# A change to a kernel

A Trainium2 kernel in raw Bass. Each change is traced through the code before it is run; then its result is given, and at the end why.

## The inputs

From the reference program:

~~~python
kernel_name = 'mk_recurrent_d1_jaxref_r4_da2846'
_drawn_inputs = setup_inputs
def setup_inputs(seed: int=0):
    np.random.seed(seed)
    _w = jnp.asarray
    def _L0_attn_setup():
        import jax, jax.numpy as jnp
        import numpy as np
        D_IN = 512
        D_OUT = 512
        NUM_HEADS = 16
        HEAD_DIM = D_OUT // NUM_HEADS
        BLOCK_SIZE = 512
        BATCH = 4
        key = jax.random.key(seed)
        k_x, k_q, k_k, k_v, k_o = jax.random.split(key, 5)
        scale = 1.0 / np.sqrt(D_IN)
        return {'x': jax.random.normal(k_x, (BATCH, BLOCK_SIZE, D_IN), dtype=jnp.float32), 'Wq': jax.random.normal(k_q, (D_OUT, D_IN), dtype=jnp.float32) * scale, 'Wk': jax.random.normal(k_k, (D_OUT, D_IN), dtype=jnp.float32) * scale, 'Wv': jax.random.normal(k_v, (D_OUT, D_IN), dtype=jnp.float32) * scale, 'Wo': jax.random.normal(k_o, (D_OUT, D_OUT), dtype=jnp.float32) * scale}
    _L0_attn_in = _L0_attn_setup()
    def _L0_ffn_setup():
        import jax, jax.numpy as jnp
        import numpy as np
        B, S, D, H = (4, 512, 512, 2048)
        def fwht(x):
            orig_shape = x.shape
            n = orig_shape[-1]
            x = x.reshape(-1, n)
            h = 1
            while h < n:
                xb = x.reshape(-1, n // (2 * h), 2, h)
                a = xb[:, :, 0, :]
                b = xb[:, :, 1, :]
                x = jnp.stack([a + b, a - b], axis=2).reshape(-1, n)
                h *= 2
            scale = jnp.asarray(1.0 / np.sqrt(n), dtype=x.dtype)
            return (x * scale).reshape(orig_shape)
        key = jax.random.key(seed)
        kx, k1, k2, k3 = jax.random.split(key, 4)
        x = jax.random.normal(kx, (B, S, D), dtype=jnp.float32)
        W1 = jax.random.normal(k1, (H, D), dtype=jnp.float32) * (1.0 / np.sqrt(D))
        W2 = jax.random.normal(k2, (D, H), dtype=jnp.float32) * (1.0 / np.sqrt(H))
        W3 = jax.random.normal(k3, (H, D), dtype=jnp.float32) * (1.0 / np.sqrt(D))
        return {'x': x, 'W1': W1, 'W2': W2, 'W3': W3}
    _L0_ffn_in = _L0_ffn_setup()
    _d = {'L0_attn_x': _L0_attn_in['x'], 'L0_attn_Wq': _L0_attn_in['Wq'], 'L0_attn_Wk': _L0_attn_in['Wk'], 'L0_attn_Wv': _L0_attn_in['Wv'], 'L0_attn_Wo': _L0_attn_in['Wo'], 'L0_ffn_W1': _L0_ffn_in['W1'], 'L0_ffn_W2': _L0_ffn_in['W2'], 'L0_ffn_W3': _L0_ffn_in['W3']}
    _x0 = _d['L0_attn_x']
    _d['L0_attn_x'] = jax.random.normal(jax.random.fold_in(jax.random.key(seed), 1), (2, 1024, 512), dtype=_x0.dtype)
    del _x0
    return _d
def setup_inputs(seed=0):
    import zlib
    import numpy as np
    out = dict(_drawn_inputs(seed))
    spreads = {}
    factors = {}
    for name, (base, spread) in spreads.items():
        noise = np.random.default_rng([zlib.crc32(name.encode()), seed]).standard_normal(out[name].shape)
        drawn = base * np.exp(spread * noise) if base else spread * noise
        out[name] = jnp.asarray(drawn.astype(out[name].dtype))
    for name, factor in factors.items():
        out[name] = (out[name] * factor).astype(out[name].dtype)
    return out
~~~

## The kernel

This version passes the check below. Parts that the changes do not touch are left out, as marked.

~~~python
import concourse.bass as bass
from concourse import mybir
from contextlib import ExitStack
import itertools
F32 = mybir.dt.float32
F32R = mybir.dt.float32r
F16 = mybir.dt.float16
BF16 = mybir.dt.bfloat16
ALU = mybir.AluOpType
ACT = mybir.ActivationFunctionType
AX = mybir.AxisListType
P = 128
B, S, D = 2, 1024, 512
HID = 2048
NH, DH = 16, 32
KT = D // P
JT = HID // P
NT = S // P
W = 512
NC = S // W
TPC = W // P
SCALE = float(DH) ** -0.5
# ... lines 23 to 33 left out
NS = len(STEPS)
# ... lines 35 to 42 left out
MT_AT = 7
# ... lines 44 to 48 left out
SQUARES_AT, W13_AT = 5, 2
# ... lines 50 to 59 left out
FFN_SHARE = [4, 5, 4, 3, 5, 3, 4, 4, 4, 3, 5, 4]
X_PARTS = [(0, 1), (1, 2), (2, 3), (3, 4), (4, 6), (6, 8)]
# ... lines 62 to 68 stand in the diff
NORM_AT = [(1, 0), (2, 0)]
FFN_ALL = NH * GROUPS * GMM
# ... lines 71 to 76 left out
def ffn_slot(i):
    return next(g for g in range(-1, SLOTS + DRAIN) if ffn_upto(g) > i)
def build(nc, x, wq, wk, wv, wo, w1w3, w2, hadamard, out):
    qk_parts = nc.dram_tensor("qk_parts", [4, D, S], F32R, kind="Internal").ap()
    w2b_dram = nc.dram_tensor("w2_butterflied", [JT, P, D], F32, kind="Internal").ap()
    g_dram = nc.dram_tensor("w2_transformed", [2, P, JT, D], F32R, kind="Internal").ap()
    ctx = ExitStack()
    with ctx:
        def sb(name, shape, dt, stack=ctx):
            return stack.enter_context(nc.sbuf_tensor(name, shape, dt))
        def bank(name, banks=1):
            return ctx.enter_context(nc.psum_tensor(name, [P, banks, W], F32))
        def sem(name):
            return ctx.enter_context(nc.semaphore(name))
        ident = sb("ident", [P, P], F32)
        had_r = sb("had_r", [P, P], F32R)
        v_scale = sb("v_scale", [P, D], F32)
        v_unscale = sb("v_unscale", [P, KT], F32)
        causal = sb("causal", [P, S], BF16)
        with ExitStack() as r:
            wv_raw = sb("wv_raw", [P, KT, D], F32, r)
# ... lines 98 to 104 stand in the diff
        w13_ssq = sb("w13_ssq", [P, JT], F32)
        w13_pow, w13_scale, w13_half, w13_unscale = (
            sb(n, [P, JT], F32) for n in ("w13_pow", "w13_scale", "w13_half", "w13_unscale"))
        with ExitStack() as r:
            hidden = sb("hidden", [P, JT, S], F32, r)
        w_hi = [sb(f"w{m}_hi", [P, KT, D], F32R) for m in range(3)]
        w_lo = [sb(f"w{m}_lo", [P, KT, D], F32R) for m in range(3)]
        wht_in = [sb(f"wht_in{i}", [P, JT, P], F32) for i in range(2)]
        with ExitStack() as r:
            xb = sb("xb", [P, NT, D], F32, r)
        with ExitStack() as r:
            qk_st = [sb(f"qk_st{i}", [P, 2, S], F32R, r) for i in (1, 2)]
        wo_hi = sb("wo_hi", [P, KT, D], F32R)
        wo_lo = sb("wo_lo", [P, KT, D], F32R)
        with ExitStack() as r:
            widths = [min(W, (c + 1) * W - k * P) for c, k in STEPS]
# ... lines 121 to 126 left out
            w13_hi0 = sb("w13_hi0", [P, 2, D], F16, r)
            w13_lo0 = sb("w13_lo0", [P, 2, D], F16, r)
# ... lines 129 to 132 left out
            qk_lo3 = sb("qk_lo3", [P, W], F32R, r)
            sb("room_before_x", [P, 2 * D - 2 * NT - 3 * P - W], F32, r)
# ... lines 135 to 141 left out
            w13_hi = [w13_hi0, sb("w13_hi1", [P, 2, D], F16, r)]
            w13_lo = [w13_lo0, sb("w13_lo1", [P, 2, D], F16, r)]
            expd = [*stage, sb("expd3", [P, W], F32, r)]
            scan = sb("scan", [P, 2, D], F32, r)
# ... lines 146 to 162 left out
        M = bank("m", 2)
        X = bank("xs")
        O = bank("o")
        const_ready = sem("const_ready")
        had_in = sem("had_in")
        phase_done = sem("phase_done")
        x_loaded = [sem(f"x_loaded{i}") for i in range(len(X_PARTS))]
        weight_in = [sem(f"weight_in{i}") for i in range(5)]
        w2_in = [sem(f"w2_in{i}") for i in range(5)]
        split_hi, split_lo = sem("split_hi"), sem("split_lo")
        stats_done, mv_done, var_done, sqrt_done, newton = (
            sem(n) for n in ("stats_done", "mv_done", "var_done", "sqrt_done", "newton"))
        xn_done, xt_ps, xt_hi_done, xt_lo_done = (
            sem(n) for n in ("xn_done", "xt_ps", "xt_hi_done", "xt_lo_done"))
        proj_ps, proj_hi_done, proj_lo_done = (sem(n) for n in ("proj_ps", "proj_hi_done", "proj_lo_done"))
        wv_in, wv_abs, bound_ps, v_scale_step, unscale_ps, unscale_done = (
            sem(n) for n in ("wv_in", "wv_abs", "bound_ps", "v_scale_step", "unscale_ps", "unscale_done"))
        wv_scaled, wv_hi_done, wv_lo_done = sem("wv_scaled"), sem("wv_hi_done"), sem("wv_lo_done")
        wo_in, wo_hi_done, wo_lo_done = sem("wo_in"), sem("wo_hi_done"), sem("wo_lo_done")
        qk_stored = [sem(f"qk_stored{i}") for i in range(NB)]
        wht_loaded = [sem(f"wht_loaded{i}") for i in range(2)]
        wht_step, wht_stored = sem("wht_step"), sem("wht_stored")
        ones_ready, ssq_ready = sem("ones_ready"), sem("ssq_ready")
        stack_in = [sem(f"stack_in{i}") for i in range(3)]
        max_ps, max_done, mt_ps, m_hi_done, m_lo_done, m_in = (
            sem(n) for n in ("max_ps", "max_done", "mt_ps", "m_hi_done", "m_lo_done", "m_in"))
        scores_ps, exp_done, mask_done, p_hi_done, p_lo_done, pv_done = (
            sem(n) for n in ("scores_ps", "exp_done", "mask_done", "p_hi_done", "p_lo_done", "pv_done"))
        max_begun, mask_begun = sem("max_begun"), sem("mask_begun")
        o_copied, rden_done, sum_done, ctx_done = (
            sem(n) for n in ("o_copied", "rden_done", "sum_done", "ctx_done"))
        x16_hi_done, x16_lo_done = sem("x16_hi_done"), sem("x16_lo_done")
        w13_scaled, w13_sum, w13_sum_ps, w13_scale_step, scan_in = sem("w13_scaled"), sem("w13_sum"), sem("w13_sum_ps"), sem("w13_scale_step"), sem("scan_in")
        w13_in, w13_hi_done, w13_lo_done = sem("w13_in"), sem("w13_hi_done"), sem("w13_lo_done")
        ffn_ps, tanh_done, gate_done, hidden_done = (
            sem(n) for n in ("ffn_ps", "tanh_done", "gate_done", "hidden_done"))
        ct_ps, ct_hi_done, ct_lo_done, attn_ps, attn_done = (
            sem(n) for n in ("ct_ps", "ct_hi_done", "ct_lo_done", "attn_ps", "attn_done"))
        w2_hi, w2_lo = ([v[:].rearrange("p k c -> p (k c)")[:, i * D:(i + 1) * D] for i in range(2)]
                        for v in (h_hi[1], h_lo[1]))
        had_ready, w2_hi_done, w2_lo_done = sem("had_ready"), sem("w2_hi_done"), sem("w2_lo_done")
        had_ps, g_hi_done, g_lo_done, g_stored = (
            sem(n) for n in ("had_ps", "g_hi_done", "g_lo_done", "g_stored"))
        g_in = [sem(f"g_in{i}") for i in range(2)]
        h_hi_done = [sem(f"h_hi_done{i}") for i in range(2)]
        h_lo_done = [sem(f"h_lo_done{i}") for i in range(2)]
        h_used = [sem(f"h_used{i}") for i in range(2)]
        silu_t, silu_s = sem("silu_t"), sem("silu_s")
        silu_a = [sem(f"silu_a{i}") for i in range(2)]
        x_again = [sem(f"x_again{i}") for i in range(2)]
        y_done = [sem(f"y_done{i}") for i in range(2)]
        y_stored = [sem(f"y_stored{i}") for i in range(2)]
        block = ctx.enter_context(nc.Block())
# ... lines 216 to 222 stand in the diff
            for s in counters:
                e.sem_inc(s, 1)
# ... lines 225 to 231 left out
        QK_GROUPS = ([(c, m, o) for c in range(NC - 1) for m in range(2) for o in range(KT)]
                     + [(NC - 1, m, o) for o in range(KT) for m in range(2)])
        NQK = len(QK_GROUPS)
        NG = NQK + NT
        FIRST_HEAD_GROUP = NQK - 2 * KT + 1
        FIRST_STACK = FIRST_HEAD_GROUP + 2
        def group_bank(g):
            return (F[0], O if g < NQK else SB[0], X if g < NQK else O, F[1])[g % 4][:, 0, :]
# ... lines 240 to 250 stand in the diff
            need, end = max(c * W, k * P), (c + 1) * W
            return min(need, end - 2 * P), need, end
        def max_parts(t):
            half = (t + 1) * P // 2
            if t >= TPC:
                return M[:].rearrange("p b w -> p (b w)")[:, W - half:W + half], [(0, half), (half, 2 * half)]
            return X[:, 0, 0:(t + 1) * P], [(0, (t + 1) * P)]
        def ct_bank(t):
            return (X[:, 0, :], M[:, 1, :])[t] if t < 2 else SB[t % 2][:, 0, :]
        def had_bank(a):
            return (X, O)[a % 2][:, 0, :]
# ... lines 262 to 267 left out
        def load_stack(sp, n):
            for part, of in enumerate((slice(0, 3, 2), slice(0, 4, 3), slice(1, 3))):
# ... lines 270 to 274 left out
        def hidden_part(n, c):
            return hidden[:, n % NH:n % NH + 1, c * W:(c + 1) * W]
# ... lines 277 to 287 left out
        MT_PLAN = {NS * (j - 1) + MT_AT: j for j in range(1, NH)}
# ... lines 289 to 295 left out
        def _(sp):
            begin_at_one(sp, *y_stored)
            def load_weight(b, i):
                if i >= 5:
                    sp.wait_ge(split_lo, split_no(b, i) - 4)
# ... lines 301 to 326 left out
            def project(b):
                for i in range(5 if b == 0 else NQ - 1, NQ):
# ... lines 329 to 331 left out
                sp.dma_start(wv_raw[:], wv.rearrange("(k p) d -> p k d", p=P)).then_inc(wv_in, 16)
                if b == 0:
                    load_slab(1)
                for g, (c, m, o) in enumerate(QK_GROUPS):
                    sp.wait_ge(proj_lo_done, b * NG + g + 1)
                    for part, src in enumerate((qk_hi, qk_lo)):
                        sp.dma_start(qk_parts[2 * m + part, o * P:(o + 1) * P, c * W:(c + 1) * W].bitcast(F32),
                                     src[g % NB][:].bitcast(F32)).then_inc(qk_stored[g % NB], 16)
# ... lines 340 to 350 stand in the diff
                            sp.wait_ge(qk_stored[i], (b * (NQK // NB) + (FIRST_HEAD_GROUP - i) // NB + 1) * QK_STORES)
                        if b > 0:
# ... lines 353 to 355 left out
                        load_stack(sp, b * NH + 1)
                for i in range(NB):
# ... lines 358 to 363 stand in the diff
                if n % NH == 0:
                    sp.wait_ge(split_lo, split_no(n // NH, 5))
                sp.dma_start(w13[:], w1w3[n % NH]).then_inc(w13_in, 16)
# ... lines 367 to 371 left out
            def heads(b):
                n0 = b * NH
                for j in range(NH):
                    n = n0 + j
# ... lines 376 to 384 stand in the diff
                    if b == 0 and j == LAST_SLAB_AT - 1:
                        store_slab(2)
                        load_slab(3)
                    if b == 0 and j == LAST_SLAB_AT + 8:
                        store_slab(D // P - 1)
                sp.wait_ge(w13_lo_done, 4 * (n0 + NH))
                for half in range(2):
                    after(sp, wo_lo_done, b * KT + 2 * half if half else 0)
                    sp.dma_start(w13[:], wo[half * 2 * P:(half + 1) * 2 * P, :].rearrange("(k p) d -> p k d", p=P)
                                 ).then_inc(wo_in, 16)
                sp.wait_ge(p_lo_done, (n0 + NH) * NS)
                if b == 0:
                    sp.wait_ge(wht_stored, D // P * 16)
# ... lines 398 to 402 left out
            def load_w2b(a):
                sp.dma_start(raw[a % 5], w2b_dram[a]).then_inc(w2_in[a % 5], 16)
# ... lines 405 to 455 left out
        def _(pool):
# ... lines 457 to 464 left out
            def slab_step(s, st, half, part):
# ... lines 466 to 475 left out
                if st == 0:
                    pool.wait_ge(wht_loaded[s % 2], (s // 2 + 1) * 16)
                    if s == D // P - 1:
# ... lines 479 to 483 left out
                if n > 1:
                    at = (slice(None), slice(part * n // 2, (part + 1) * n // 2))
                    o, a, c = dv[at][:, :, half, :], sv[at][:, :, 0, :], sv[at][:, :, 1, :]
                else:
                    at = slice(part * h * P // 2, (part + 1) * h * P // 2)
                    o, a, c = dv[:, :, half, at], sv[:, :, 0, at], sv[:, :, 1, at]
                pool.tensor_tensor(o, a, c, ALU.subtract if half else ALU.add).then_inc(wht_step, 1)
            def transform_slab(s, stages=4):
                for st in range(stages):
# ... lines 493 to 499 left out
                pool.affine_select(out=e, in_=e, compare_op=ALU.is_ge, fill=0.0, base=0, pattern=[[1, P]],
                                   channel_multiplier=-1).then_inc(mask_done, 1)
# ... lines 502 to 508 stand in the diff
                pool.tensor_tensor(w13_lo[n % 2][at], w13[at], w13_hi[n % 2][at], ALU.subtract
                                   ).then_inc(w13_lo_done, 1)
# ... lines 511 to 524 left out
            def heads(b):
                for j in range(NH):
# ... lines 527 to 531 left out
                    if j + 1 < NH:
                        for piece in range(4):
                            pool.wait_ge(exp_done, n * NS + 4 + piece)
                            w13_low(n + 1, piece)
# ... lines 536 to 547 left out
            for b in range(B):
# ... lines 549 to 551 left out
                if b == 0:
                    pool.memset(ones_r[:].bitcast(F32), 1.0).then_inc(ones_ready, 1)
                    pool.memset(w13_ssq[:], 0.0).then_inc(ssq_ready, 1)
# ... lines 555 to 564 left out
        def _(act):
            def split_weight(b, i):
                act.wait_ge(weight_in[i % 5], weights_loaded(b, i))
                act.activation(w_hi[i // KT][:, i % KT, :], raw[i % 5], ACT.Copy).then_inc(split_hi, 1)
            def split_wv(b, kt):
                act.wait_ge(wv_scaled, b * KT + kt + 1)
                act.activation(w_hi[2][:, kt, :], wv_raw[:, kt, :], ACT.Copy).then_inc(wv_hi_done, 1)
# ... lines 572 to 575 left out
            def xt(b, t):
# ... lines 577 to 579 left out
                act.activation(xt_hi[:, :, t * P:(t + 1) * P], xt_bank(t).rearrange("p (k c) -> p k c", k=KT),
                               ACT.Copy).then_inc(xt_hi_done, 1)
            def x16(b, t):
                act.wait_ge(xt_lo_done, b * NT + t + 1)
                act.activation(x16_hi[:, :, t * P:(t + 1) * P], xt_bank(t).rearrange("p (k c) -> p k c", k=KT),
                               ACT.Copy, scale=X_TOP).then_inc(x16_hi_done, 1)
            def project(b):
                def qk(g):
                    act.wait_ge(proj_ps, b * NG + g + 1)
                    if b > 0 or g >= NB:
                        act.wait_ge(qk_stored[g % NB], (b * NQK + g) // NB * QK_STORES)
                    act.activation(qk_hi[g % NB][:], group_bank(g), ACT.Copy,
                                   scale=SCALE if QK_GROUPS[g][1] == 0 else 1.0).then_inc(proj_hi_done, 1)
# ... lines 593 to 599 left out
                for g in range(NQK):
# ... lines 601 to 606 left out
                    for t in XT_AFTER.get(g, ()):
                        xt(b, t)
                    if g - 1 in WV_AT:
                        for kt in WV_AT[g - 1]:
# ... lines 611 to 619 stand in the diff
                for t in range(NT):
                    g = NQK + t
# ... lines 622 to 629 stand in the diff
                act.wait_ge(scores_ps, q + 1)
                after(act, p_lo_done, q - NE + 1)
                act.activation(expd[q % NE][:, 0:end - need], SB[q % 2][:, 0, need - start:end - start],
                               ACT.Exp).then_inc(exp_done, 1)
            def probs_hi(q):
# ... lines 635 to 640 left out
                act.activation(p_hi[s][:], expd[q % NE][:, 0:end - need], ACT.Copy
                               ).then_inc(p_hi_done, 1)
            def copy_o(n, c):
                act.wait_ge(pv_done, n * NS + (NS if c else TPC))
                after(act, ctx_done, (n - 1) * NC + c + 1)
                act.activation(o_sb[c][:], O[:, 0, 0:TPC * VN].rearrange("p (t v) -> p t v", v=VN), ACT.Copy
                               ).then_inc(o_copied, 1)
            def tanh(n, c):
                act.wait_ge(ffn_ps, n * GROUPS + 2 * c + 1)
                if n == 3 * KT and c == 0:
                    act.wait_ge(wht_step, D // P * 16)
                if n == 3 * KT + 2 and c == 0:
                    act.wait_ge(wht_stored, D // P * 16)
                after(act, w13_scale_step, scale_steps(n) if n < NH else 0)
                act.activation(hidden_part(n, c), F[0][:], ACT.Tanh, scale=w13_half[:, n % NH:n % NH + 1]).then_inc(tanh_done, 1)
            def w13_squares(n):
                if n == 0:
                    act.wait_ge(w13_in, 16)
# ... lines 659 to 677 stand in the diff
                n0 = b * NH
                act.preload_act_table(ACT.Exp)
                act.wait_ge(split_lo, split_no(b, NQ))
                for i in range(NB):
                    act.wait_ge(qk_stored[i], (b + 1) * (NQK // NB) * QK_STORES)
                for g in range(SLOTS + DRAIN):
# ... lines 684 to 690 left out
                    if 1 <= g <= SLOTS:
                        probs_hi(n0 * NS + g - 1)
# ... lines 693 to 700 stand in the diff
                        maxima_hi(n0 + MT_PLAN[g - 1])
                    if 0 <= g - SLOTS - CT_AT - 1 < 2:
                        ct_high(b, g - SLOTS - CT_AT - 1)
            def ct_high(b, t):
# ... lines 705 to 707 left out
                act.activation(ct_hi[t % 2][:], ct_bank(t).rearrange("p (k c) -> p k c", k=KT),
                               ACT.Copy).then_inc(ct_hi_done, 1)
            def tail(b):
                def hidden_hi(t, halves=(0, 1)):
                    for i in halves:
                        act.wait_ge(h_used[i], 1 + t + b * NT)
                        act.activation(h_hi[i][:], hidden[:, i * (JT // 2):(i + 1) * (JT // 2), bass.ds(t * P, P)],
                                       ACT.Copy).then_inc(h_hi_done[i], 1)
                def w2_high(a):
# ... lines 717 to 719 left out
                    act.activation(w2_hi[a % 2], raw[a % 5], ACT.Copy).then_inc(w2_hi_done, 1)
                def attn_copy(t):
                    act.wait_ge(attn_ps, b * NT + t + 1)
                    act.activation(ctx_nat[:, t, :], M[:, t % 2, :], ACT.Copy).then_inc(attn_done, 1)
# ... lines 724 to 743 left out
                def gate(tp, i):
                    act.wait_ge(h_used[1], 1 + tp * 2 + (i + 1 + b * NT))
                    act.wait_ge(y_stored[i], 1 + (tp + b * NT // 2) * 16)
                    act.activation(y[i][:], F[i][:, 0, :], ACT.Tanh, scale=0.5).then_inc(silu_t, 1)
# ... lines 748 to 770 left out
        def _(dve):
            begin_at_one(dve, *silu_a)
            def split_weight(b, i):
                dve.wait_ge(split_hi, split_no(b, i) + 1)
                hi, lo = w_hi[i // KT], w_lo[i // KT]
                dve.tensor_tensor(lo[:, i % KT, :], raw[i % 5], hi[:, i % KT, :].bitcast(F32),
                                  ALU.subtract).then_inc(split_lo, 1)
# ... lines 778 to 796 left out
            def scale_wv(b, kt):
                dve.wait_ge(v_scale_step, 2)
                dve.wait_ge(wv_in, (b + 1) * 16)
                dve.tensor_tensor(wv_raw[:, kt, :], wv_raw[:, kt, :], v_scale[:], ALU.mult).then_inc(wv_scaled, 1)
            def split_wv(b, kt):
                dve.wait_ge(wv_hi_done, b * KT + kt + 1)
                dve.tensor_tensor(w_lo[2][:, kt, :], wv_raw[:, kt, :], w_hi[2][:, kt, :].bitcast(F32),
                                  ALU.subtract).then_inc(wv_lo_done, 1)
# ... lines 805 to 810 left out
            def normalise(b, half):
                tiles, c = range(half * TPC, (half + 1) * TPC), slice(half * TPC, (half + 1) * TPC)
                n = 2 * b + half
                for t in tiles:
# ... lines 815 to 827 left out
                for t in tiles:
                    dve.tensor_scalar(xb[:, t, :], xb[:, t, :], mv[:, t, 0:1], rstd[:, t:t + 1],
                                      ALU.subtract, ALU.mult).then_inc(xn_done, 1)
            def xt(b, t):
                dve.wait_ge(xt_hi_done, b * NT + t + 1)
                at = (slice(None), slice(None), slice(t * P, (t + 1) * P))
                dve.tensor_tensor(xt_lo[at], xt_bank(t).rearrange("p (k c) -> p k c", k=KT),
                                  xt_hi[at].bitcast(F32), ALU.subtract).then_inc(xt_lo_done, 1)
            def x16(b, t):
                dve.wait_ge(x16_hi_done, x16_no(b, t))
                at = (slice(None), slice(None), slice(t * P, (t + 1) * P))
                dve.scalar_tensor_tensor(x16_lo[at], xt_bank(t).rearrange("p (k c) -> p k c", k=KT), X_TOP,
# ... lines 840 to 858 stand in the diff
                def qk(g):
                    dve.wait_ge(proj_hi_done, b * NG + g + 1)
                    ps, hi = group_bank(g), qk_hi[g % NB][:].bitcast(F32)
                    dve.scalar_tensor_tensor(qk_lo[g % NB][:], ps, SCALE if QK_GROUPS[g][1] == 0 else 1.0, hi,
                                             ALU.mult, ALU.subtract).then_inc(proj_lo_done, 1)
# ... lines 864 to 871 left out
                for g in range(NQK):
# ... lines 873 to 877 left out
                        normalise(b, 1)
                    for t in XT_AFTER.get(g, ()):
# ... lines 880 to 887 stand in the diff
                                wv_absolute(kt)
                        if g == BOUND_AFTER:
                            scale_of_v(0)
                            scale_of_v(1)
                        if g == NQK - 1:
# ... lines 893 to 899 left out
                for t in range(NT):
                    heads_of = lambda v: v.rearrange("p (h d) -> p h d", h=NH)
                    for r in MAX_BEFORE.get(t, []):
                        maxima(b * NH, r)
                    g = NQK + t
# ... lines 905 to 910 stand in the diff
                    if t == MT_BEFORE - 1:
                        maxima_lo(b * NH)
                for r in range(FIRST_MAX_AT.count(None)):
                    maxima(b * NH + 1, r)
            def maxima(n, r):
                t = MAX_ORDER[r]
                width = (t + 1) * P
# ... lines 918 to 920 left out
                dve.tensor_tensor_reduce(out=bank, in0=bank,
                                         in1=causal[:, S - width:S], scale=1.0, scalar=LOWEST, op0=ALU.add,
                                         op1=ALU.max, accum_out=mx[n % 2][:, t:t + 1]).then_inc(max_done, 1)
            def maxima_lo(n):
                dve.wait_ge(m_hi_done, n + 1)
                dve.scalar_tensor_tensor(m_lo[:], X[0:NT, 0, 0:P], -1.0, m_hi[:].bitcast(F32), ALU.mult,
# ... lines 927 to 933 left out
            def split_wo(b, kt):
# ... lines 935 to 937 left out
                dve.tensor_scalar(wo_hi[:, kt, :], w13[:, kt % 2, :], v_unscale[:, kt:kt + 1], None, ALU.mult
                                  ).then_inc(wo_hi_done, 1)
                dve.wait_ge(wo_hi_done, b * KT + kt + 1)
                dve.scalar_tensor_tensor(wo_lo[:, kt, :], w13[:, kt % 2, :], v_unscale[:, kt:kt + 1],
# ... lines 942 to 950 left out
            def hide(n, c):
                dve.wait_ge(gate_done, n * NC + c + 1)
                dve.wait_ge(ffn_ps, n * GROUPS + 2 * c + 2)
                after(dve, w13_scale_step, scale_steps(n) if n < NH else 0)
                dve.scalar_tensor_tensor(hidden_part(n, c), hidden_part(n, c), w13_unscale[:, n % NH:n % NH + 1],
                                         F[1][:], ALU.mult, ALU.mult).then_inc(hidden_done, 1)
            def heads(b):
                n0 = b * NH
                for g in range(SLOTS + DRAIN):
                    j, s = divmod(g, NS)
                    for jm, r in MAX_PLAN.get(g - 1, []):
# ... lines 962 to 968 left out
                    for jf, c, m in GROUP_PLAN.get(g - 1, []):
# ... lines 970 to 972 left out
                            hide(n0 + jf, c)
                    if g - 1 in WO_PLAN:
# ... lines 975 to 982 stand in the diff
                dve.wait_ge(ct_hi_done, b * NT + t + 1)
                dve.tensor_tensor(ct_lo[t % 2][:], ct_bank(t).rearrange("p (k c) -> p k c", k=KT),
                                  ct_hi[t % 2][:].bitcast(F32), ALU.subtract).then_inc(ct_lo_done, 1)
            def tail(b):
# ... lines 987 to 992 left out
                def w2_low(a):
# ... lines 994 to 996 left out
                    dve.tensor_tensor(w2_lo[a % 2], raw[a % 5], w2_hi[a % 2].bitcast(F32), ALU.subtract
# ... lines 998 to 1052 left out
        def _(pe):
# ... lines 1054 to 1069 left out
            def project(b):
                def first_groups():
                    def products(g, p):
                        r = QK_GROUPS[g][2]
                        w, v = (w_hi, w_hi, w_lo)[p][0], (xt_hi, xt_lo, xt_hi)[p]
                        for kt in range(KT):
                            if g == 0 and p == 0:
                                pe.wait_ge(split_hi, split_no(b, kt) + 1)
                            if g == 0 and p == 2:
                                pe.wait_ge(split_lo, split_no(b, kt) + 1)
# ... lines 1080 to 1092 left out
                def group(g):
                    if g >= 4:
                        pe.wait_ge(proj_lo_done, b * NG + g - 3)
                    elif b > 0 and g == 3:
                        pe.wait_ge(silu_a[1], 1 + b * (NT // 2))
                    o = group_bank(g)
                    if g < NQK:
                        c, m, r = QK_GROUPS[g]
                        pe.wait_ge(xt_lo_done, b * NT + (c + 1) * TPC)
                        pe.wait_ge(split_lo, split_no(b, (m + 1) * KT))
                    else:
                        t, m = g - NQK, 2
                        pe.wait_ge(wv_lo_done, (b + 1) * KT)
                    for kt in range(KT):
                        if g < NQK:
                            a = [w[m][:, kt, r * P:(r + 1) * P] for w in (w_hi, w_lo)]
                            v = [xt[:, kt, c * W:(c + 1) * W] for xt in (xt_hi, xt_lo)]
# ... lines 1110 to 1120 left out
                for g in range(2, NG):
                    if g - NQK in MAX_BEFORE:
                        pe.wait_ge(proj_lo_done, b * NG + NQK)
                        pe.wait_ge(unscale_done, 1)
                        for r in MAX_BEFORE[g - NQK]:
                            maxima(b * NH, r)
                    if g - NQK == MT_BEFORE:
                        transpose_maxima(b * NH)
                    group(g)
                    for t in XT_AFTER.get(g, ()):
                        transpose_xn(b, t)
                    if b == 0 and g == BOUND_AFTER:
# ... lines 1133 to 1139 stand in the diff
                pe.wait_ge(proj_lo_done, (b + 1) * NG - 3)
                ffn(b * NH, 0, FFN_PRE)
            def bound_of_v():
# ... lines 1143 to 1145 left out
                for kt in range(KT):
                    pe.wait_ge(wv_abs, kt + 1)
                    pe.matmul(M[:, 0, :], ones_r[:], w_lo[2][:, kt, :], start=kt == 0, stop=kt == KT - 1
                              ).then_inc(bound_ps, 1)
            def transpose_v_scale():
                pe.wait_ge(v_scale_step, 2)
                pe.wait_ge(x16_lo_done, x16_no(0, 7))
                for kt in range(KT):
# ... lines 1154 to 1160 stand in the diff
                t, q, k = MAX_ORDER[r], q_st[n % NH % 3], k_st[n % NH % 3]
                if r == 0:
                    pe.wait_ge(stack_in[n % NH % 3], stacks_loaded(n))
                if r == 1:
# ... lines 1165 to 1172 stand in the diff
                                   start=True, stop=True)
                mm.then_inc(max_ps, 1)
            def transpose_maxima(n):
                pe.wait_ge(max_done, (n + 1) * NT)
                pe.transpose(X[0:NT, 0, 0:P], mx[n % 2][:], ident[:]).then_inc(mt_ps, 1)
# ... lines 1178 to 1186 left out
            def context(q):
# ... lines 1188 to 1190 left out
                if s == 0 and n % NH == 0:
                    pe.wait_ge(proj_lo_done, (n // NH + 1) * NG)
# ... lines 1193 to 1204 left out
            def ffn(n, first, end):
                for i in range(first, end):
# ... lines 1207 to 1211 left out
                    if g == 1 and k == 0 and n % NH == 0:
                        pe.wait_ge(proj_lo_done, (n // NH + 1) * NG)
                    if k == 0:
                        after(pe, hidden_done if m else gate_done, n * NC + c)
                    w = (w13_hi, w13_hi, w13_lo)[p][n % 2][:, m, kt * P:(kt + 1) * P]
                    v = (x16_hi, x16_lo, x16_hi)[p][:, kt, c * W:(c + 1) * W]
# ... lines 1218 to 1220 left out
            def heads(b):
                n0 = b * NH
                pe.wait_ge(ones_ready, 4 * (b + 1) + 1)
                pe.wait_ge(proj_lo_done, (b + 1) * NG - 2)
# ... lines 1225 to 1230 left out
                for g in range(SLOTS + DRAIN):
# ... lines 1232 to 1237 left out
                    for jm, r in MAX_PLAN.get(g, []):
# ... lines 1239 to 1241 left out
                    for first, end in CTX_PLAN.get(g, []):
                        for q in range(first, end):
# ... lines 1244 to 1251 stand in the diff
                        pe.wait_ge(max_done, (n0 + NH) * NT)
                        pe.wait_ge(m_lo_done, n0 + NH)
# ... lines 1254 to 1323 left out
def kernel(L0_attn_x, L0_attn_Wq, L0_attn_Wk, L0_attn_Wv, L0_attn_Wo, L0_ffn_W1, L0_ffn_W2, L0_ffn_W3):
# ... lines 1325 to 1327 left out
    def tiles(w):
# ... lines 1329 to 1339 left out
        "w1w3": np.ascontiguousarray(np.stack([tiles(L0_ffn_W1), tiles(L0_ffn_W3)], axis=2)),
# ... lines 1341 to 1350 left out
~~~

## The check

Each version is built for the chip and then run in the instruction-level simulator with its race detector on. The run must end, and the outputs must be finite and agree with the reference within bounds. A version can fail by a data race, a semaphore race, a deadlock, NaN or inf, wrong values, a read of memory that it has not written, or a refusal by the build. The simulator fills memory that was never written with NaN and refuses most reads of bytes that still belong to an earlier tile. The race detector takes semaphore waits and drains, with what follows from them, as order. Queue order serves between TensorE's matmuls and transposes, except in the row-tile case below; on another engine it does not order a compute instruction's write after an earlier compute instruction's read, whatever the distance. It also counts as data races, when nothing orders them, two engines on one PSUM bank and 32-partition quadrant, reads included; two matmuls from different row tiles of one tiling mode into one bank and quadrant; and two Pool instructions in which different Q7 cores both read or both write the same 16 partitions, the cores being counted from each operand's start partition. A wait on an engine's compute instruction covers its earlier compute instructions. Most reads of SBUF or PSUM bytes last written under another tensor's name are refused, padding included.

## Change 1, to the kernel above

~~~diff
--- before.py
+++ after.py
@@ -62,7 +62,10 @@
 XT_AFTER = {4: (4,), 5: (5,), 6: (6, 7)}
 X16_AFTER = {2: (0,), 3: (1,), 4: (2, 3), 7: (6, 7), 8: (4,), 9: (5,)}
 X16_ORDER = [t for g in sorted(X16_AFTER) for t in X16_AFTER[g]]
-SQUARES_AFTER, SUM_AFTER = (2 * KT, 3 * KT), 3 * KT + 1
+SCAN_AFTER = {10: (1,), 13: (2, 3)}
+SQUARES_AFTER = {8: (0,), 13: (1,)}
+SQUARES_OF_V = {4: (2,), 5: (3,)}
+SCAN_FIRST, SCAN_GROUP = 4, 3
 SPLIT_WK_AFTER, ROOT_AFTER = 1, 2
 BUSY_FIRST, BUSY_LAST = 42, 6
 STATS_AT = [(0, 1), (1, 1)]
@@ -98,7 +101,8 @@
             wht_mid = sb("wht_mid", [P, JT, P], F32, r)
         ctx_nat = sb("ctx_nat", [P, NT, D], F32)
         w13 = sb("w13", [P, 2, D], F32)
-        stage = [sb(f"stage{i}", [P, D], F32) for i in range(3)]
+        stages = sb("stages", [P, 3, D], F32)
+        stage = [stages[:, i, :] for i in range(3)]
         stats = sb("stats", [P, NT, 6], F32)
         mv = sb("mv", [P, NT, 2], F32)
         var, std, rstd, tmp = (sb(n, [P, NT], F32) for n in ("var", "std", "rstd", "tmp"))
@@ -216,7 +220,7 @@
         NQ = 2 * KT
         def split_no(b, i):
             return b * NQ + i
-        raw = [*(t[:] for t in stage), w13[:, 0, :], w13[:, 1, :]]
+        raw = [*stage, w13[:, 0, :], w13[:, 1, :]]
         def weights_loaded(b, i):
             return (b * len(range(i % 5, NQ, 5)) + i // 5 + 1) * 16
         def begin_at_one(e, *counters):
@@ -240,11 +244,17 @@
         def xt_bank(t):
             return (SB[0][:, 0, :], SB[1][:, 0, :], M[:, 0, :], M[:, 1, :])[t % 4]
         def w13_sum_bank(n):
-            return M[:, 0, W - 2:W] if n == 0 else X[:, 0, W - 1:W]
+            return X[:, 0, W - len(scan_groups[n]):W]
+        scan_groups = [range(1), range(1, SCAN_FIRST)] + [range(t, t + SCAN_GROUP) for t in range(SCAN_FIRST, NH, SCAN_GROUP)]
+        SUM_PLAN = {scan_groups[n][-1] - SCAN_FIRST: n for n in range(1, len(scan_groups))}
+        def scan_tile(t):
+            if t < SCAN_FIRST:
+                return (w13[:], stages[:, 0:2, :], wv_raw[:, 0:2, :], wv_raw[:, 2:4, :])[t]
+            return scan[:]
         def tiles_of(n):
-            return slice(0, 2) if n == 0 else slice(n, n + 1)
-        def scale_steps(n):
-            return 5 * max(n, 1)
+            return slice(scan_groups[n][0], scan_groups[n][-1] + 1)
+        def scale_steps(t):
+            return 5 * next(n + 1 for n, tiles in enumerate(scan_groups) if t in tiles)
         def x16_no(b, t):
             return b * NT + X16_ORDER.index(t) + 1
         def score_cols(c, k):
@@ -340,11 +350,10 @@
                     if b == 0 and g in SLABS:
                         step, slab = SLABS[g]
                         step(slab)
+                    if b == 0:
+                        for t in SCAN_AFTER.get(g, ()):
+                            scan_w13(t)
                     if g == KT:
-                        if b == 0:
-                            sp.wait_ge(split_lo, 5)
-                            sp.dma_start(w13[:], w1w3[1]).then_inc(scan_in, 16)
-                            sp.wait_ge(w13_sum, 1)
                         load_w13(b * NH)
                     if g == FIRST_STACK:
                         for i in range(NB):
@@ -358,6 +367,14 @@
                     sp.wait_ge(qk_stored[i], (b + 1) * (NQK // NB) * QK_STORES)
                 load_w13(b * NH + 1)
                 store_maxima(b * NH)
+            def scan_w13(t):
+                if t > SCAN_FIRST:
+                    sp.wait_ge(w13_sum, t)
+                elif t == 1:
+                    sp.wait_ge(split_lo, NQ)
+                elif t == 2:
+                    sp.wait_ge(wv_lo_done, KT)
+                sp.dma_start(scan_tile(t), w1w3[t]).then_inc(scan_in, 16)
             def load_w13(n):
                 after(sp, w13_lo_done, 4 * n)
                 after(sp, wo_lo_done, n // NH * KT)
@@ -376,9 +393,8 @@
                     if j + 2 < NH:
                         after(sp, scores_ps, n * NS)
                         load_stack(sp, n + 2)
-                        if b == 0:
-                            sp.wait_ge(w13_sum, n + 2)
-                            sp.dma_start(scan[:], w1w3[n + 2]).then_inc(scan_in, 16)
+                        if b == 0 and j + SCAN_FIRST < NH:
+                            scan_w13(j + SCAN_FIRST)
                         load_w13(n + 2)
                     if j + 1 < NH:
                         store_maxima(n + 1)
@@ -502,7 +518,7 @@
             def w13_low(n, piece):
                 pool.wait_ge(w13_hi_done, n + 1)
                 at = (slice(None), piece // 2, slice(piece % 2 * (D // 2), (piece % 2 + 1) * (D // 2)))
-                if piece % 2 == 0:
+                if piece % 2 == 0 and n % NH > 0:
                     pool.tensor_scalar(w13[:, piece // 2, :], w13[:, piece // 2, :], w13_scale[:, n % NH:n % NH + 1],
                                        None, ALU.mult).then_inc(w13_scaled, 1)
                 pool.wait_ge(w13_scaled, 2 * n + piece // 2 + 1)
@@ -611,9 +627,9 @@
                             split_wv(b, kt)
                     for t in X16_AFTER.get(g, ()):
                         x16(b, t)
-                    if b == 0 and g in SQUARES_AFTER:
-                        w13_squares(1 - SQUARES_AFTER.index(g))
-                w13_high(b * NH)
+                    if b == 0:
+                        for t in SQUARES_AFTER.get(g, ()):
+                            w13_squares(t)
                 if b == 0:
                     act.wait_ge(had_in, 16)
                     act.activation(had_r[:], had[:], ACT.Copy).then_inc(had_ready, 1)
@@ -622,8 +638,19 @@
                     act.wait_ge(proj_ps, b * NG + g + 1)
                     act.activation(vparts[:, t, :, 0:DH], group_bank(g).rearrange("p (h d) -> p h d", h=NH),
                                    ACT.Copy).then_inc(proj_hi_done, 1)
+                    if t == 1:
+                        scale_first(b * NH)
+                        w13_high(b * NH)
+                    if b == 0:
+                        for tile in SQUARES_OF_V.get(t, ()):
+                            w13_squares(tile)
                     if t == MT_BEFORE - 1:
                         maxima_hi(b * NH)
+            def scale_first(n):
+                act.wait_ge(w13_in, (n + 1) * 16)
+                act.wait_ge(w13_scale_step, scale_steps(0))
+                for m in range(2):
+                    act.activation(w13[:, m, :], w13[:, m, :], ACT.Copy, scale=w13_scale[:, 0:1]).then_inc(w13_scaled, 1)
             def exp(q):
                 c, k = STEPS[q % NS]
                 start, need, end = score_cols(c, k)
@@ -659,19 +686,23 @@
                 else:
                     act.wait_ge(scan_in, n * 16)
                 act.wait_ge(ssq_ready, 1)
-                squares, raw_tile = (w13_hi[0], w13) if n < 2 else (scan, scan)
-                act.activation(squares[:], raw_tile[:], ACT.Square, accum_out=w13_ssq[:, n:n + 1]).then_inc(w13_sum, 1)
+                act.activation(scan_tile(n) if n else w13_hi[0][:], scan_tile(n), ACT.Square,
+                               accum_out=w13_ssq[:, n:n + 1]).then_inc(w13_sum, 1)
             def w13_high(n):
                 if n < NH:
                     act.wait_ge(w13_scale_step, scale_steps(n))
                 act.wait_ge(w13_in, (n + 1) * 16)
                 after(act, ffn_ps, (n - 1) * GROUPS)
-                act.activation(w13_hi[n % 2][:], w13[:], ACT.Copy, scale=w13_scale[:, n % NH:n % NH + 1]
-                               ).then_inc(w13_hi_done, 1)
+                if n % NH == 0:
+                    act.wait_ge(w13_scaled, 2 * n + 2)
+                    act.activation(w13_hi[n % 2][:], w13[:], ACT.Copy).then_inc(w13_hi_done, 1)
+                else:
+                    act.activation(w13_hi[n % 2][:], w13[:], ACT.Copy, scale=w13_scale[:, n % NH:n % NH + 1]
+                                   ).then_inc(w13_hi_done, 1)
             def maxima_hi(n):
                 act.wait_ge(mt_ps, n + 1)
-                if 1 <= n < NH - 1:
-                    act.wait_ge(w13_sum_ps, n + 1)
+                if n - 1 in SUM_PLAN:
+                    act.wait_ge(w13_sum_ps, SUM_PLAN[n - 1] + 1)
                 after(act, m_in, n * 32)
                 act.activation(m_hi[:], X[0:NT, 0, 0:P], ACT.Copy, scale=-1.0).then_inc(m_hi_done, 1)
             def heads(b):
@@ -693,8 +724,8 @@
                     for jf, c, m in GROUP_PLAN.get(g - 1, []):
                         if m == 0:
                             tanh(n0 + jf, c)
-                    if b == 0 and s == SQUARES_AT and j + 2 < NH:
-                        w13_squares(j + 2)
+                    if b == 0 and s == SQUARES_AT and j + SCAN_FIRST < NH:
+                        w13_squares(j + SCAN_FIRST)
                     if s == W13_AT and j + 1 < NH:
                         w13_high(n0 + j + 1)
                     if g - 1 in MT_PLAN:
@@ -840,19 +871,18 @@
                                          x16_hi[at], ALU.mult, ALU.subtract).then_inc(x16_lo_done, 1)
             def scale_of_w13(n):
                 at = (slice(None), tiles_of(n))
-                first = scale_steps(n) - 5
                 power, scale = (v[at].bitcast(mybir.dt.int32) for v in (w13_pow, w13_scale))
-                dve.wait_ge(w13_sum_ps, max(n, 1))
+                dve.wait_ge(w13_sum_ps, n + 1)
                 dve.tensor_scalar(power, w13_sum_bank(n).bitcast(mybir.dt.int32), 1, 0x7F800000,
                                   ALU.logical_shift_right, ALU.bitwise_and).then_inc(w13_scale_step, 1)
-                dve.wait_ge(w13_scale_step, first + 1)
+                dve.wait_ge(w13_scale_step, 5 * n + 1)
                 dve.tensor_scalar(scale, power, 0x7F800000, 0, ALU.bitwise_xor, ALU.bitwise_or
                                   ).then_inc(w13_scale_step, 1)
                 dve.tensor_scalar(w13_half[at], w13_pow[at], 2.0 ** 49 / X_TOP, None, ALU.mult
                                   ).then_inc(w13_scale_step, 1)
                 dve.scalar_tensor_tensor(w13_unscale[at], w13_pow[at], 2.0 ** 100 / X_TOP ** 2, w13_pow[at], ALU.mult,
                                          ALU.mult).then_inc(w13_scale_step, 1)
-                dve.wait_ge(w13_scale_step, first + 2)
+                dve.wait_ge(w13_scale_step, 5 * n + 2)
                 dve.tensor_scalar(w13_scale[at], w13_scale[at], 2.0 ** -51, 2.0 ** 76, ALU.mult, ALU.min
                                   ).then_inc(w13_scale_step, 1)
             def project(b):
@@ -880,8 +910,6 @@
                         xt(b, t)
                     for t in X16_AFTER.get(g, ()):
                         x16(b, t)
-                    if b == 0 and g == SUM_AFTER:
-                        scale_of_w13(0)
                     if b == 0:
                         if g in WV_ABS_AFTER:
                             for kt in WV_ABS_AFTER[g]:
@@ -905,6 +933,8 @@
                     dve.wait_ge(proj_hi_done, b * NG + g + 1)
                     dve.tensor_tensor(vparts[:, t, :, DH:2 * DH], heads_of(group_bank(g)), vparts[:, t, :, 0:DH],
                                       ALU.subtract).then_inc(proj_lo_done, 1)
+                    if b == 0 and t == 0:
+                        scale_of_w13(0)
                     if t in ONES_AFTER:
                         dve.memset(k_st[ONES_AFTER.index(t)][STACK:STACK + 2, :].bitcast(F32), 1.0
                                    ).then_inc(ones_ready, 1)
@@ -975,8 +1005,8 @@
                         split_wo(b, WO_PLAN[g - 1])
                     if g - 1 in MT_PLAN:
                         maxima_lo(n0 + MT_PLAN[g - 1])
-                        if b == 0 and MT_PLAN[g - 1] + 1 < NH:
-                            scale_of_w13(MT_PLAN[g - 1] + 1)
+                        if b == 0 and MT_PLAN[g - 1] - 1 in SUM_PLAN:
+                            scale_of_w13(SUM_PLAN[MT_PLAN[g - 1] - 1])
                     if 0 <= g - SLOTS - CT_AT - 1 < 2:
                         ct_low(b, g - SLOTS - CT_AT - 1)
             def ct_low(b, t):
@@ -1133,7 +1163,8 @@
                         bound_of_v()
                     if b == 0 and g == 3 * KT:
                         transpose_v_scale()
-                    if b == 0 and g == SUM_AFTER:
+                    if b == 0 and g == NQK:
+                        pe.wait_ge(proj_lo_done, NQK - 1)
                         sum_of_squares(0)
                 for r in range(FIRST_MAX_AT.count(None)):
                     maxima(b * NH + 1, r)
@@ -1154,7 +1185,7 @@
                     mm = pe.transpose(M[:, 1, kt * P:(kt + 1) * P], v_scale[:, kt * P:(kt + 1) * P], ident[:])
                 mm.then_inc(unscale_ps, 1)
             def sum_of_squares(n):
-                pe.wait_ge(w13_sum, max(n, 1) + 1)
+                pe.wait_ge(w13_sum, scan_groups[n][-1] + 1)
                 pe.matmul(w13_sum_bank(n), ones_r[:].bitcast(F32), w13_ssq[:, tiles_of(n)], start=True, stop=True
                           ).then_inc(w13_sum_ps, 1)
             def maxima(n, r):
@@ -1165,8 +1196,10 @@
                     after(pe, m_lo_done, n)
                 else:
                     after(pe, max_done, n * NT + r - 1)
-                if r == 1 and 2 <= n < NH:
-                    pe.wait_ge(w13_scale_step, scale_steps(n) - 4)
+                if r == 1 and n == 0:
+                    pe.wait_ge(w13_scale_step, 1)
+                if r == 1 and n - 2 in SUM_PLAN:
+                    pe.wait_ge(w13_scale_step, 5 * SUM_PLAN[n - 2] + 1)
                 bank, parts = max_parts(t) if t else (X[:, 0, 0:2 * P], [(0, 2 * P)])
                 for at, end in parts:
                     mm = pe.matmul(bank[:, at:end], q[0:STACK, t * P:(t + 1) * P], k[0:STACK, at:end],
@@ -1244,8 +1277,8 @@
                             context(n0 * NS + q)
                     if g in MT_PLAN:
                         transpose_maxima(n0 + MT_PLAN[g])
-                        if b == 0 and MT_PLAN[g] + 1 < NH:
-                            sum_of_squares(MT_PLAN[g] + 1)
+                        if b == 0 and MT_PLAN[g] - 1 in SUM_PLAN:
+                            sum_of_squares(SUM_PLAN[MT_PLAN[g] - 1])
                     some_ffn(ffn_upto(g) - kept, ffn_upto(g))
                     if g == SLOTS + CT_AT:
                         pe.wait_ge(ctx_done, (n0 + NH - 1) * NC + 1)
~~~

### Trace

**Step 1. The hunks in order.**
1. Constants: `SCAN_AFTER`, `SQUARES_AFTER`, `SQUARES_OF_V`, `SCAN_FIRST = 4`, `SCAN_GROUP = 3` replace the old pair.
2. `stages` becomes one tensor [P, 3, D]; `stage` and the first three of `raw` are views of it.
3. `w13_sum_bank`, `scan_groups`, `SUM_PLAN`, `scan_tile`, `tiles_of`, `scale_steps`: X columns, ssq columns, semaphore counts.
4. SP `project`: `scan_w13` after groups 10 and 13; the old scan of tile 1 into `w13` and its two waits go.
5. `scan_w13`: DMA into `scan_tile(t)`, incrementing `scan_in`.
6. SP `heads`: tile j+4 instead of j+2.
7. Pool `w13_low`: no scaling for tile 0 of a batch.
8. ACT: squares moved, `scale_first` added, `w13_high` after V tile 1.
9. `w13_squares`, `w13_high`, `maxima_hi`: new targets and waits.
10. DVE `scale_of_w13`: counts by group, first call after V tile 0, later ones by `SUM_PLAN`.
11. PE: `sum_of_squares(0)` after group 16, new waits in `maxima`, `SUM_PLAN` in `heads`.

**Step 2. Numbers.**
KT = 4, NC = 2, NT = 8, so NQK = 8 + 8 = 16, NG = 24, NQ = 8. `scan_groups` is [0], [1..3], [4..6], [7..9], [10..12], [13..15]. `SUM_PLAN` maps -1 to 1 (3 - 4), 2 to 2, 5 to 3, 8 to 4, 11 to 5. Group n gives five steps, so tile 1 needs 10 and tile 15 needs 30.

**Step 3. Does the first sum have all its parts, in a free bank?**
ACT squares tile 0 after group 8 on `w13_in` 16, so `w13_sum` 1 is tile 0. PE, after group 16, has `pe.wait_ge(proj_lo_done, NQK - 1)`, that is 15, and `sum_of_squares(0)` waits `w13_sum` 1. The bank is X column 511. X was last used by group 14 (14 % 4 = 2), whose low part is increment 15. From group 16 on, `group_bank` gives SB[0], O or F there. DVE reads the sum after V tile 0 on `w13_sum_ps` 1. The bank is free and the count is right.

**Step 4. Can ACT and DVE stop each other at `scale_first`?**
After V tile 1, ACT waits `scale_steps(0)` = 5. DVE does these after tile 0's low part, which needs ACT's tile 0 high part and PE's group 16. None depends on ACT's tile 1 work. In `scale_of_w13` the waits are 5n+1 and 5n+2, matching the second and fifth instructions for n = 0. No cycle.

**Step 5. Is the in-place scaling of `w13` ordered?**
`scale_first` writes `w13` after `squares(0)` read it. The chain `w13_sum`, `w13_sum_ps`, `w13_scale_step` 5 orders the write after the read. `w13_high` then waits `w13_scaled` 2n + 2 = 2 for n = 0. Pool's `w13_low(0)` waits `w13_hi_done` 1 and `w13_scaled` 1 and 2, both met. For n = 16, `w13_in` 272 follows the load, which follows `w13_lo_done` 64, so Pool's earlier increments precede ACT's. Closed.

**Step 6. Is tile 1's landing place free?**
`scan_w13(1)` writes `stages[:, 0:2, :]`, which is raw 0 and 1. Those slots held weights 5 and 6. The line `sp.wait_ge(split_lo, NQ)` waits for all eight splits. The c = 0, m = 1 groups need these splits too, so the wait is met by group 10. The name is `stages` for all these writers. Free.

**Step 7. Is the landing place of tiles 2 and 3 free?**
They go to `wv_raw[:, 0:2, :]` and `wv_raw[:, 2:4, :]`. `scan_w13(2)` waits `wv_lo_done` KT = 4, after which the scaled `wv_raw` has been read by ACT and DVE. Tile 3 follows on the same queue, so it is issued after that wait. The memory itself is free.

**Step 8. Which increments can meet ACT's wait for tile 2?**
At group 13 the SP loop is `for t in SCAN_AFTER.get(g, ())` with t = 2, 3. For t = 3 none of the branches in `scan_w13` holds: 3 > 4 is false, and it is neither 1 nor 2. So SP issues tile 2 and at once tile 3, both `.then_inc(scan_in, 16)`.
ACT's reader for tile 2, after V tile 4, is `act.wait_ge(scan_in, n * 16)` = 32; for tile 3 after V tile 5 it is 48.
With tile 1 landed the counter is 16. Tile 2 adds 16 and tile 3 adds 16, and both are in flight together. The Trainium skill's DMA page says a DMA's parts finish independently, completion is not FIFO per issuing engine, and two DMAs in flight on one semaphore can let the earlier count be met by the later one's increments. So 32 can be reached by, for instance, 8 of tile 2 and 8 of tile 3, or wholly by tile 3.
ACT would then square `wv_raw[:, 0:2, :]` in place while tile 2 is still landing.

**Step 9. Does anything else separate the two?**
A separating line would be a wait between the two issues, or ACT waiting 48 before tile 2. `scan_w13(3)` has no wait, and `squares(2)` is called first, from `SQUARES_OF_V = {4: (2,), 5: (3,)}`. V groups on PE wait `wv_lo_done`, which is before the scan and says nothing of it. V work in between is no order. The old scheme had one tile in flight: each later tile was issued after `sp.wait_ge(w13_sum, n + 2)`. Here that holds only for t > 4. The question stays open against the change.

**Step 10. The neighbours on `scan_in`.**
Tile 1 against tile 2: taken through ACT's splits alone, SP's wait on `wv_lo_done` covers `squares(1)` only if the last `split_wv` on ACT comes after group 13's squares; `WV_AT` is left out. Tile 4 in `heads` has no wait of its own on tile 3. What `store_maxima(0)` waits for is left out, so that order is not settled here. Tile 5 waits `w13_sum` 5, meaning tile 4 was squared; from there on one tile is in flight.

**Step 11. The later sums.**
`sum_of_squares(1)` runs with key -1: `MT_PLAN[g] - 1 in SUM_PLAN` would need MT_PLAN = 0, while its values begin at 1. So the call must come from left-out lines, or from none. The same key in `maxima_hi` (n = 0) and `maxima` (n = 1) would wait for `w13_sum_ps` 2 and step 6. But `SUM_PLAN`'s first key is `scan_groups[1][-1] - SCAN_FIRST` = 3 - 4 = -1, and the printed tests `n - 1 in SUM_PLAN` and `n - 2 in SUM_PLAN` meet it at n = 0 and n = 1.

**Step 12. Correction and follow-up of step 11.**
In the heads loop `MT_PLAN[g] - 1` starts at 0, so -1 is not reached there. `maxima_hi(0)` in `project` does test -1, and waits `w13_sum_ps` 2. The PE code printed for `transpose_maxima(b * NH)` shows no `sum_of_squares(1)` beside it, and on DVE the unchanged `maxima_lo(b * NH)` has no `scale_of_w13(1)`. With all printed call sites counted, group 1's sum is never made.
ACT then waits at `maxima_hi(0)` for `w13_sum_ps` 2; the next sum comes in `heads` on PE. PE's `heads` needs `proj_lo_done`, which needs ACT's remaining V tiles, or `m_lo_done`, which needs `maxima_hi(0)`. That is a cycle on every schedule, unless the premise on `MT_PLAN` is off. Its printed definition is `{NS * (j - 1) + MT_AT: j for j in range(1, NH)}`, so j = 1 gives 0.

**Step 13. Recheck of the keys.**
`transpose_maxima(n0 + MT_PLAN[g])` with j = 1 is head 1, and j - 1 = 0 is not a key. Keys are -1, 2, 5, 8, 11, so heads 3, 6, 9, 12 carry groups 2 to 5, and group 1 belongs to head 0, transposed in `project`. The printed PE line `transpose_maxima(b * NH)` is followed directly by `group(g)`, and DVE's `maxima_lo(b * NH)` directly by the `for r in range(FIRST_MAX_AT.count(None))` loop. Neither is elided or changed. The wait for 2 has no producer before it.

**Step 14. Weighing.**
Two faults stand. On a chip an early pass of the shared `scan_in` count is possible on some schedules. The missing group 1 sum stops ACT at `maxima_hi(0)` on every schedule: the next increments of `w13_sum_ps` lie in PE's `heads` behind `proj_lo_done` of V tiles that ACT has yet to copy, or behind the maxima of head 0. The forecast is a hang, with the semaphore race as the runner-up.

Verdict before the run: it deadlocks (chance of passing: 4 in 100).

### Result

The version failed with a semaphore race.

~~~text
SemaphoreRace: SP (I-137) increments semaphore 182:scan_in from 16 to 32 and is not ordered after Activation (I-2596)'s wait for it >= 16, which can be met by SP (I-114) (incremented it to 16) and also by this update: on hardware the wait may pass after either.
~~~

## Trying a fix

Step 10 left this neighbour open: SP I-114 is tile 1, I-137 is tile 2, and Activation I-2596 is the wait for 16 in `w13_squares(1)`. `wv_lo_done` does not place the update to 32 behind it. Steps 8 and 13 name two further faults, mended too: tiles 2 and 3, and group 1's missing sum.

~~~diff
--- before.py
+++ after.py
@@ -369,5 +369,7 @@
                 store_maxima(b * NH)
             def scan_w13(t):
-                if t > SCAN_FIRST:
+                if t > 1:
+                    sp.wait_ge(scan_in, (t - 1) * 16)
+                if t >= SCAN_FIRST:
                     sp.wait_ge(w13_sum, t)
                 elif t == 1:
@@ -702,5 +704,5 @@
             def maxima_hi(n):
                 act.wait_ge(mt_ps, n + 1)
-                if n - 1 in SUM_PLAN:
+                if n > 0 and n - 1 in SUM_PLAN:
                     act.wait_ge(w13_sum_ps, SUM_PLAN[n - 1] + 1)
                 after(act, m_in, n * 32)
@@ -941,4 +943,6 @@
                     if t == MT_BEFORE - 1:
                         maxima_lo(b * NH)
+                if b == 0:
+                    scale_of_w13(1)
                 for r in range(FIRST_MAX_AT.count(None)):
                     maxima(b * NH + 1, r)
@@ -1167,4 +1171,7 @@
                         pe.wait_ge(proj_lo_done, NQK - 1)
                         sum_of_squares(0)
+                if b == 0:
+                    pe.wait_ge(m_lo_done, 1)
+                    sum_of_squares(1)
                 for r in range(FIRST_MAX_AT.count(None)):
                     maxima(b * NH + 1, r)
~~~

SP now issues each scan only after every earlier `scan_in` increment, so ACT's waits for 16, 32 and 48 are unambiguous. Group 1 is summed after all V tiles, when `m_lo_done` 1 frees X and tile 3 is squared, and DVE scales it before head 1's maxima. The main risk is the left-out placement of the maxima and memory reuse, which may hide another race; a pass is likelier than not. Chance of passing: 72 in 100.

The patched version passed the check.

The patched version was not run on a chip. The patch cures the `scan_in` fault. It gives up the overlap of tiles 2 and 3: SP holds tile 3, and the stores behind it, until tile 2 has landed. Tile 4 also gains the wait for `w13_sum` 4, that is, for tile 3's square, since `t > SCAN_FIRST` became `t >= SCAN_FIRST`. From tile 4 on, the new wait on `scan_in` adds nothing to the one on `w13_sum`. The added group 1 sum and its `n > 0` were not tested alone.

## Why change 1 failed

The deciding rule is the message's: an increment that a `>=` wait did not count, but that can also help to meet it, must be ordered after the wait, or after the increments that the wait counted. Before the change `sp.wait_ge(w13_sum, 1)`, and later `sp.wait_ge(w13_sum, n + 2)`, kept one scan in flight. For the second fault: a wait needs a producer that the waiting engine does not itself hold up.

A chip could be harmed too: the Trainium skill's DMA page says that two DMAs in flight on one semaphore can let a count be met before the earlier one has landed, so ACT could square a partly landed tile.

The trace in hindsight. Steps 8 and 9 found the right mechanism, but on tiles 2 and 3. Step 10 put the reported pair aside: "covers `squares(1)` only if the last `split_wv` on ACT comes after group 13's squares".

The false step is 14, which ranked a hang first because it occurs on every schedule. It did not ask which is reached first in the program. Tile 2 is issued at group 13, in the Q/K loop, while the blocking `maxima_hi(b * NH)` stands in the later V loop at `t == MT_BEFORE - 1`. ACT's wait for tile 1 and tile 2's increment do not lie behind the wait that blocks, so the hang cannot hide them.

The second fault is sound by the code, though not run alone: key -1 in `SUM_PLAN` makes head 0 wait for `w13_sum_ps` 2, and group 2's sum needs `w13_sum` 7 from the blocked ACT. The patched version supplies group 1's sum at the end of `project` and skips key -1 in `maxima_hi`.

To carry over. When a change lets several DMAs on one semaphore be in flight where one was before, check that each later increment is ordered after the wait for the earlier count, or after the increments which that wait counted. When two faults stand, compare where in the program each is reached before ranking them.
